# A change to a kernel

A Trainium2 kernel in raw Bass. Each change is traced through the code before it is run; then its result is given, and at the end why.

## The inputs

The reference program's inputs, by name, type and shape:

~~~text
L0_attn_x: float32 [2, 1024, 128]
L0_attn_in_proj_w: float32 [512, 128]
L0_attn_conv_w: float32 [256, 1, 4]
L0_attn_conv_b: float32 [256]
L0_attn_x_proj_w: float32 [96, 256]
L0_attn_dt_proj_w: float32 [256, 64]
L0_attn_dt_proj_b: float32 [256]
L0_attn_A_log: float32 [256, 16]
L0_attn_Dp: float32 [256]
L0_attn_out_proj_w: float32 [128, 256]
L0_ffn_weight: float32 [128, 128]
L0_ffn_bias: float32 [128]
L1_attn_A_log: float32 [16]
L1_attn_B: float32 [16, 128]
L1_attn_C: float32 [128, 16]
L1_attn_D: float32 [128]
L1_attn_W_delta: float32 [128, 128]
L1_attn_b_delta: float32 [128]
L1_ffn_Wr: float32 [128, 8]
L1_ffn_norm_w: float32 [8, 128]
L1_ffn_Wg: float32 [8, 128, 256]
L1_ffn_Wu: float32 [8, 128, 256]
L1_ffn_Wd: float32 [8, 256, 128]
L1_ffn_f_norm: float32 [128]
L1_ffn_fWg: float32 [128, 64]
L1_ffn_fWu: float32 [128, 64]
L1_ffn_fWd: float32 [64, 128]
~~~

## The kernel

This version passes the check below. Parts that the changes do not touch are left out, as marked.

~~~python
from contextlib import ExitStack
import concourse.bass as bass
from concourse import mybir
F32 = mybir.dt.float32
F32R = mybir.dt.float32r
F16 = mybir.dt.float16
BF16 = mybir.dt.bfloat16
F8 = mybir.dt.float8e4
U32 = mybir.dt.uint32
ALU = mybir.AluOpType
ACT = mybir.ActivationFunctionType
AX = mybir.AxisListType
P = 128
BATCH, LENGTH = 2, 1024
TOKENS = BATCH * LENGTH
CHUNK = 512
BLOCKS = CHUNK // P
CHUNKS = TOKENS // CHUNK
PER_BATCH = LENGTH // CHUNK
HALVES = 2
INNER = HALVES * P
STATE = 16
RANK = 64
TAPS = 4
EXPERTS = 8
HIDDEN = 256
SIDE = 64
# ... lines 28 to 36 stand in the diff
PARAMS = {
    "ident": P, "conv_w": HALVES * TAPS, "conv_b": HALVES, "dt_b": HALVES, "a_log": HALVES * STATE,
    "skip": HALVES, "in_x": HALVES * P, "in_res": INNER, "x_proj": HALVES * 96, "dt_proj": INNER,
    "out_proj": HALVES * P, "ffn_w": P, "ffn_b": P, "l1_b": STATE, "l1_c": P, "l1_d": 1, "l1_delta": P,
    "l1_delta_b": 1, "l1_a_log": 1, "router": EXPERTS, "norm_w": EXPERTS, "f_norm": 1,
    "side_g": SIDE, "side_u": SIDE, "side_d": P, "before": P, "index": EXPERTS,
}
AT, _n = {}, 0
for _k, _w in PARAMS.items():
    AT[_k] = (_n, _w)
# ... lines 47 to 53 stand in the diff
        "step": tuple(n - 0.75 for n in STEP),
        "fin": (35.5,),
        "pre 1": (-15.5, -15, -14.5, -14, -13.25, -13.25, -13.25, -13.25),
# ... lines 57 to 64 stand in the diff
        "down": (25.25, 25.75, 26.75, 28.25, 29.25, 29.75, 30.75, 31.25, 32),
        "pre 1": (-15.5, -15, -14.5, -14.25, -14, -14, -13.25, -13.25),
        "tail 3": (17.5, 18.5, 19.1, 19.25, 20.35, 20.5, 20.75, 21.5, 22.25, 22.75, 23, 23, 23.5, 23.85, 24.25, 24.75),
        "gate 3": (24, 24, 24.75, 26.75, 27.75, 28.5, 28.5, 29.25, 30.25),
        "up 3": (24.5, 25.25, 25.5, 26.5, 28, 28.5, 29.5, 30, 30.75),
        "down 3": (25.25, 25.75, 26.5, 28, 29, 29.5, 30.5, 31, 31.5),
# ... lines 71 to 77 stand in the diff
        "split": (-13.26, 0.2, 2.1, 4, 5.9, 7.8, 9.7, 11.6),
        "pre 1": (-15.5, -15, -14.25, -14.25, -13.75, -13.5, -13.25, -13.25),
        "tail 3": (17.5, 18, 18.75, 19.1, 20.1, 20.5, 20.5, 21.25, 22.25, 22.25, 22.25, 22.5, 23.5, 23.85, 24.25, 24.75),
# ... lines 81 to 96 stand in the diff
        "fin": (33, 33.5),
        "split": (1.2, 3.1, 5, 6.9, 8.8, 10.7, 12.6, 14.5),
        "delta 1": (-11.25,),
        "tail 3": (17.5, 18.5, 18.75, 19.1, 20.1, 20.5, 20.5, 21.5, 22.25, 22.75, 23, 23, 23.5, 23.85, 24.25, 24.75),
        "join 3": (24.5, 25.25, 25.5, 27.5, 28.25, 28.75, 29.75, 30.75, 31.25),
        "accum 3": (26, 26.75, 27, 28.5, 29.5, 30, 31, 31.5, 32.5),
    },
}
class Marks:
    def __init__(self, sem, names):
        self.sem, self.names = sem, names.split()
        assert len(set(self.names)) == len(self.names)
    def done(self, c, name):
        return c * len(self.names) + self.names.index(name) + 1
def build(nc, x_t, params, w_gate, w_up, w_down, bc_dram, out):
    with ExitStack() as ctx:
        def sb(name, shape, dt=F32):
            return ctx.enter_context(nc.sbuf_tensor(name, shape, dt))
        def bank(name):
            return ctx.enter_context(nc.psum_tensor(name, [P, 512], F32))
        def sem(name):
            return ctx.enter_context(nc.semaphore(name))
# ... lines 119 to 122 left out
        ident = par_of("ident")
        conv_w, conv_b, dt_b = par_of("conv_w"), par_of("conv_b"), par_of("dt_b")
        skip = par_of("skip")
        in_x = par_of("in_x").rearrange("p (h m) -> p h m", h=HALVES)
        in_res = par_of("in_res")
        x_proj = par_of("x_proj").rearrange("p (h m) -> p h m", h=HALVES)
# ... lines 129 to 131 left out
        w_in = {k: [sb(f"{k}{part}", [P, EXPERTS, HIDDEN], F32R) for part in range(2)] for k in ("wg", "wu")}
        wd = sb("wd", [P, EXPERTS, 2, P])
        conv_proj = sb("conv_proj", [P, HALVES, TAPS, P])
        skip_diag = sb("skip_diag", [P, HALVES, P])
        decay_rate = sb("decay_rate", [P, HALVES, STATE])
# ... lines 137 to 142 left out
        before = sb("before", [P, P], BF16)
        ones = sb("ones", [P, P], BF16)
        eps = sb("eps", [P, 2])
        side_g = sb("side_g", [P, SIDE])
        side_u = sb("side_u", [P, SIDE])
        gelu = sb("gelu", [P, GROUP, 2, CHUNK])
        hidden = sb("hidden", [P, 2, 2, CHUNK])
# ... lines 150 to 153 left out
        conv_diag = sp_relu[:, :, :].rearrange("p h (k d) -> p h k d", k=TAPS)
        ffn_t, ffn_t2, ffn_t3, ffn_big = (acc[:, i, :] for i in range(4))
        w_loaded = {"wg": gelu[:, 0:2, :, :].rearrange("p r f (e n) -> p (r f e) n", n=HIDDEN),
                    "wu": hidden[:, :, :, :].rearrange("p r f (e n) -> p (r f e) n", n=HIDDEN)}
        l1_ln = l1_abs = gelu[:, 0, 0, :]
        l1_exp = gelu[:, 0, 1, :]
        l1_relu = gelu[:, 1, 0, :]
# ... lines 161 to 167 stand in the diff
        sp_exp = sb("sp_exp", [P, HALVES, CHUNK])
# ... lines 169 to 179 stand in the diff
        var_log = sb("var_log", [P, BLOCKS])
        rstd = sb("rstd", [P, BLOCKS])
        shift = sb("shift", [P, BLOCKS])
        x1_bias = sb("x1_bias", [P, BLOCKS, P])
        x1_q = sb("x1_q", [P, CHUNK], F8)
        ffn_out = sb("ffn_out", [P, BLOCKS, P], F16)
        r2 = x2 = x1_bias
# ... lines 187 to 194 left out
        hn_t = sb("hn_t", [P, CHUNK])
        hn_parts = [sb(f"hn_part{part}", [P, CHUNK], F32R) for part in range(2)]
# ... lines 197 to 215 left out
        net_weight = sb("net_weight", [P, BLOCKS, NETS])
        weight, overflow = net_weight[:, :, 0:EXPERTS], net_weight[:, :, EXPERTS]
# ... lines 218 to 220 left out
        moments4 = sb("moments4", [P, BLOCKS, 2])
        var_log4 = sb("var_log4", [P, BLOCKS])
# ... lines 223 to 238 stand in the diff
        loaded_gate = sem("loaded_gate")
        loaded_up = sem("loaded_up")
# ... lines 241 to 243 left out
        setup_dve = Marks(sem("setup_dve"), "diag zero skip_diag rate ones clip small_a clip_half half_a "
                          "big small mask diff mix cast before l1_diag side_g side_u")
        setup_act = Marks(sem("setup_act"), "a_exp l1_exp conv0 conv1")
        setup_pe = Marks(sem("setup_pe"), "conv0 conv1")
        split_act = sem("split_act")
        split_dve = sem("split_dve")
        pre_pe = Marks(sem("pre_pe"), "conv0 conv1 res0 res1 low dt0 dt1")
        skip_pe = sem("skip_pe")
        pre_act = Marks(sem("pre_act"), "u0 u1 gate0 gate1 low abs0 relu0 abs1 relu1 exp0 exp1 ln0 ln1")
# ... lines 253 to 271 stand in the diff
        gelu_act = sem("gelu_act")
        up_pe = sem("up_pe")
        hidden_dve = sem("hidden_dve")
        down_pe = sem("down_pe")
        acc_dve = sem("acc_dve")
        fin_act = Marks(sem("fin_act"), "l rstd result")
        fin_dve = Marks(sem("fin_dve"), "st mo sh")
        def after(eng, marks, c, name):
            eng.wait_ge(marks.sem, marks.done(c, name))
        def tokens(c):
# ... lines 282 to 287 stand in the diff
            places = PLACES[engine]
            order = sorted((STATE * c + at, c, i, k) for i, kind in enumerate(parts)
                           for c in range(1 if kind == "split" else CHUNKS)
                           for k, at in enumerate(places.get(f"{kind} {c}", places[kind])))
            for i in range(len(parts)):
                mine = [(c, k) for _, c, j, k in order if j == i]
                assert mine == sorted(mine)
            kinds = list(parts.values())
            for _, c, i, k in order:
                kinds[i](c, k)
        block = ctx.enter_context(nc.Block())
        @block.sync
        def _(sp):
            sp.dma_start(par[:, 0:FIRST_COLS], params[:, 0:FIRST_COLS]).then_inc(loaded_first, 16)
            for c in range(CHUNKS):
                b, t0 = tokens(c)
                sp.dma_start(x_in[:, b, TAPS - 1 + t0:TAPS - 1 + t0 + CHUNK],
                             x_t[:, c * CHUNK:(c + 1) * CHUNK]).then_inc(loaded_x[c], 16)
                if c == 0:
                    sp.dma_start(par[:, FIRST_COLS:], params[:, FIRST_COLS:]).then_inc(loaded_rest, 16)
            sp.dma_start(w_loaded["wg"], w_gate).then_inc(loaded_gate, 16)
# ... lines 309 to 340 stand in the diff
                             result[:, :, :]).then_inc(stored, 16)
            run("sync", pre=pre, step=step, fin=fin)
            sp.wait_ge(stored, 16 * CHUNKS)
        @block.tensor
        def _(pe):
            mm, turn = nc.tensor.matmul, nc.tensor.transpose
            def setup():
# ... lines 348 to 354 stand in the diff
                    return
                q = c % 2
                b, t0 = tokens(c)
                bank_ = pre_bank(c, k)
                if k < 2:
                    if c == 0 and k == 0:
                        after(pe, setup_act, 0, "conv1")
# ... lines 362 to 369 stand in the diff
                                  start=(tap == 0), stop=(tap == TAPS - 1))
                elif k < 4:
                    if c:
                        after(pe, pre_act, c, ("u0", "u1")[k - 2])
                    last = mm(bank_[:, :], block_of(in_res, k - 2), x_in[:, b, TAPS - 1 + t0:TAPS - 1 + t0 + CHUNK],
                              start=True, stop=True)
# ... lines 376 to 408 stand in the diff
                if k == 0:
# ... lines 410 to 419 stand in the diff
                                      start=False, stop=(j == BLOCKS - 1 and h == 1))
                    last.then_inc(tail_pe.sem, 1)
                if k == 2:
                    after(pe, tail_act, c, "x1")
                    for j in range(BLOCKS):
                        last = turn(block_of(ps_g[1][:, :], j), x1[:, j, :], ident)
# ... lines 426 to 431 stand in the diff
                if k == 5:
                    after(pe, tail_act, c, "x2")
                    for j in range(BLOCKS):
                        last = turn(block_of(ps_g[0][:, :], j), x2[:, j, :], ident)
                    last.then_inc(tail_pe.sem, 1)
                if k == 6:
                    after(pe, tail_act, c, "x2t")
                    mm(ps_u[0][:, :], par_of("l1_delta"), x2_t[:, :], start=True, stop=True).then_inc(tail_pe.sem, 1)
                    mm(ps_u[1][0:STATE, :], par_of("l1_b"), x2_t[:, :], start=True, stop=True).then_inc(tail_pe.sem, 1)
                if k == 7:
                    after(pe, tail_dve, c, "sp")
                    mm(ps_g[1][0:STATE, :], mean_w[:, :], l1_sp[:, :], start=True, stop=True).then_inc(tail_pe.sem, 1)
# ... lines 444 to 456 left out
                if k == 12:
                    after(pe, tail_act, c, "hnt")
                    for j in range(BLOCKS):
                        last = mm(ps_g[1][:, j * EXPERTS:(j + 1) * EXPERTS], hn_t[:, j * P:(j + 1) * P],
                                  par_of("router"), start=True, stop=True)
# ... lines 462 to 471 stand in the diff
                        for i in range(j):
# ... lines 473 to 485 stand in the diff
                    if c == 0:
# ... lines 487 to 510 stand in the diff
                if e == 0:
                    after(pe, tail_dve, c, "late")
                elif c < LAST or e > 1:
                    pe.wait_ge(acc_dve, m - (c == LAST))
                for j in range(BLOCKS):
                    for f in range(2 if e < EXPERTS else 1):
# ... lines 517 to 526 left out
        def _(act):
            def do(marks, out_, in_, func, **kw):
                nc.scalar.activation(out_, in_, func, **kw).then_inc(marks.sem, 1)
            def copy(marks, out_, in_, **kw):
                nc.scalar.copy(out_, in_, **kw).then_inc(marks.sem, 1)
            def setup():
                act.wait_ge(loaded_first, 16)
                act.wait_ge(pool_const, 3)
                do(setup_act, decay_rate[:, :, :], par_of("a_log").rearrange("p (h n) -> p h n", h=HALVES), ACT.Exp)
                act.wait_ge(loaded_rest, 16)
# ... lines 537 to 551 stand in the diff
                        after(act, tail_pe, c - 2, "r1")
                    do(pre_act, res_gate[:, q, k - 2, :], pre_bank(c, k)[:, :], ACT.Silu)
                    if k == 3:
                        nc.scalar.preload_act_table_set(EXP_LN)
                elif k == 4:
# ... lines 557 to 567 left out
                else:
                    for h in range(HALVES):
                        after(act, pre_act, c, f"abs{h}")
                        do(pre_act, sp_exp[:, h, :], sp_abs[:, h, :], ACT.Exp, scale=-1.0)
                    for h in range(HALVES):
                        after(act, pre_act, c, f"exp{h}")
                        do(pre_act, sp_ln[:, h, :], sp_exp[:, h, :], ACT.Ln, bias=1.0)
            def split(c, e):
                for kind, loaded in (("wg", loaded_gate), ("wu", loaded_up)):
# ... lines 577 to 596 stand in the diff
                do(marks, out_, log, ACT.Exp, scale=-0.5)
            def normalise(marks, out_, of, scales, shifts):
                for j in range(BLOCKS):
                    last = nc.scalar.activation(out_[:, j, :], of(j), ACT.Identity,
                                                bias=shifts[:, j:j + 1], scale=scales[:, j:j + 1])
                last.then_inc(marks.sem, 1)
            def tail(c, k):
# ... lines 604 to 659 left out
            def gate(c, e):
                m = NETS * c + e
                rows = P if e < EXPERTS else SIDE
                for f in range(2 if e < EXPERTS else 1):
                    inc = 1 if e < EXPERTS else 2
# ... lines 665 to 671 stand in the diff
                if k == 0:
# ... lines 673 to 680 left out
            run("scalar", pre=pre, split=split, step=step, tail=tail, gate=gate, fin=fin)
        @block.gpsimd
        def _(pool):
# ... lines 684 to 721 stand in the diff
            def do(marks, ins):
                ins.then_inc(marks.sem, 1)
# ... lines 724 to 758 left out
                do(setup_dve, v.tensor_copy(before[:, :], par_of("before")))
                do(setup_dve, v.scalar_tensor_tensor(l1_diag[:, :], ident, par_of("l1_d"), ident, ALU.mult, ALU.add))
                do(setup_dve, v.tensor_scalar(side_g[:, :], par_of("side_g"), par_of("f_norm"), None, ALU.mult))
                do(setup_dve, v.tensor_scalar(side_u[:, :], par_of("side_u"), par_of("f_norm"), None, ALU.mult))
                v.memset(picked_before[:, :], 0.0)
                v.memset(picked_sum[:, :], 0.0)
            def split(c, e):
                norm = par_of("norm_w")[:, e:e + 1]
                for i, (kind, loaded) in enumerate((("wg", loaded_gate), ("wu", loaded_up))):
                    high, low_part = (x[:, e, :] for x in w_in[kind])
                    dve.wait_ge(loaded, 16)
                    dve.wait_ge(split_act, 2 * e + i + 1)
                    v.scalar_tensor_tensor(low_part, w_loaded[kind][:, e, :], norm, high, ALU.mult,
                                           ALU.subtract).then_inc(split_dve, 1)
# ... lines 773 to 779 stand in the diff
                for h in range(HALVES):
                    own(pre_dve, c, f"t{h}")
                    do(pre_dve, v.tensor_tensor(delta[:, q, h, :], sp_exp[:, h, :], delta[:, q, h, :], ALU.subtract))
                for h in range(HALVES):
                    own(pre_dve, c, f"a{h}")
                    do(pre_dve, v.tensor_tensor(delta[:, q, h, :], delta[:, q, h, :], sp_relu[:, h, :], ALU.add))
                for h in range(HALVES):
# ... lines 787 to 811 stand in the diff
                do(marks, last)
# ... lines 813 to 816 left out
            def layer_norm_shift(marks, act_marks, c, r, means, scales, shifts):
                after(dve, act_marks, c, r)
                do(marks, v.scalar_tensor_tensor(shifts[:, :], means, -1.0, scales[:, :], ALU.mult, ALU.mult))
            def each(ap):
# ... lines 821 to 830 stand in the diff
                if k == 2:
                    layer_norm_shift(tail_dve, tail_act, c, "rstd1", moments[:, :, 0], rstd, shift)
                if k == 4:
                    after(dve, tail_act, c, "ffn")
                    after(dve, tail_pool, c, "bias")
                    do(tail_dve, v.tensor_tensor(r2[:, :, :], ffn_out[:, :, :], x1_bias[:, :, :], ALU.add))
# ... lines 837 to 851 left out
                if k == 8:
# ... lines 853 to 855 left out
                    first = c % PER_BATCH == 0
# ... lines 857 to 931 left out
            def join(c, e):
                m = NETS * c + e
                rows = P if e < EXPERTS else SIDE
                inc = 1 if e < EXPERTS else 2
                if m >= 2:
                    dve.wait_ge(down_pe, m - 1)
# ... lines 938 to 944 stand in the diff
                dve.wait_ge(down_pe, m + 1)
                if e:
                    dve.wait_ge(acc_dve, m)
# ... lines 948 to 952 left out
                last.then_inc(acc_dve, 1)
            def fin(c, k):
                if k == 0:
                    dve.wait_ge(acc_dve, NETS * (c + 1))
# ... lines 957 to 962 left out
                    do(fin_dve, last)
# ... lines 964 to 970 stand in the diff
    from concourse.bass_utils import run_bass_kernel_spmd
# ... lines 972 to 1016 left out
    ins.append(nc.dram_tensor("bc_dram", (2, 2 * STATE, CHUNK), F32, kind="Internal").ap())
# ... lines 1018 to 1021 left out
~~~

## The check

Each version is built for the chip and then run in the instruction-level simulator with its race detector on. The run must end, and the outputs must be finite and agree with the reference within bounds. A version can fail by a data race, a semaphore race, a deadlock, NaN or inf, wrong values, a read of memory that it has not written, or a refusal by the build. The simulator fills memory that was never written with NaN and refuses most reads of bytes that still belong to an earlier tile. The race detector takes semaphore waits and drains, with what follows from them, as order. Queue order serves between TensorE's matmuls and transposes, except in the row-tile case below; on another engine it does not order a compute instruction's write after an earlier compute instruction's read, whatever the distance. It also counts as data races, when nothing orders them, two engines on one PSUM bank and 32-partition quadrant, reads included; two matmuls from different row tiles of one tiling mode into one bank and quadrant; and two Pool instructions in which different Q7 cores both read or both write the same 16 partitions, the cores being counted from each operand's start partition. A wait on an engine's compute instruction covers its earlier compute instructions. Most reads of SBUF or PSUM bytes last written under another tensor's name are refused, padding included.

## Change 1, to the kernel above

~~~diff
--- before.py
+++ after.py
@@ -28,9 +28,12 @@
 CAPACITY = 512
 LN_EPS = 1e-5
 RMS_EPS = 1e-6
-RING = 5
-STEPS = CHUNKS * STATE
-LEAD = 2
+UNITS = HALVES * STATE
+STEPS = CHUNKS * UNITS
+RING = 3
+DRIVES = 5
+PRODUCTS = 5
+ROWS = 4
 GROUP = 3
 NETS = EXPERTS + 1
 EXP_LN = "natural_log_exp_and_others"
@@ -47,7 +50,7 @@
     _n += _w
 PARAM_COLS = _n
 FIRST_COLS = AT["out_proj"][0]
-STEP = tuple(range(STATE))
+STEP = tuple(k / HALVES for k in range(UNITS))
 PLACES = {
     "sync": {
         "pre": (-15.5, -15, -14.75, -12.25, -11.25, -11.25, -11.25, -11),
@@ -57,8 +60,8 @@
     },
     "tensor": {
         "pre": (-15.5, -14.75, -14.5, -14.5, -14, -14, -13.5, -13.25),
-        "skip": (0.85,),
-        "finish": (3.5, 5.5, 7.5, 9.5, 11.5, 14.5, 15.5, 16.6),
+        "skip": (0.85, 8.85),
+        "finish": tuple(n + 1.3 for n in STEP),
         "tail": (17.5, 18.5, 19.1, 19.25, 20.25, 20.35, 20.5, 21.5, 22.25, 22.75, 23, 23, 23.5, 23.85, 24.25, 24.75),
         "gate": (24, 24, 24.5, 26.5, 28, 28.75, 29.25, 29.5, 30.25),
         "up": (24.5, 25.25, 25.75, 27.25, 28.25, 28.75, 29.75, 30.25, 31.25),
@@ -71,7 +74,7 @@
     },
     "scalar": {
         "pre": (-15.5, -15, -14.5, -14.5, -13.75, -13.5, -13.25, -13.25),
-        "step": tuple(n - 1.5 for n in STEP),
+        "step": tuple(n - 0.7 for n in STEP),
         "tail": (17.5, 18, 18.75, 19.1, 19.5, 20, 20.1, 21.25, 22.25, 22.25, 22.25, 22.5, 23.5, 23.85, 24.25, 24.75),
         "gate": (24, 24.5, 24.75, 26.5, 28, 28.75, 29.25, 29.5, 30.25),
         "fin": (32.5, 33),
@@ -81,16 +84,16 @@
         "gate 3": (24, 24.5, 25, 26.75, 27.75, 28.5, 28.5, 29.25, 30.25),
     },
     "gpsimd": {
-        "du": (-2.5,),
+        "du": (-2.6, 6.4),
         "step": tuple(n - 1.5 for n in STEP),
         "tail": (17, 18, 19.35, 19.5, 20.5, 20.5, 20.6, 21.5, 22.25, 22.75, 23, 23, 23.5, 23.85, 24.25, 24.75),
-        "pair": (2.8, 4.8, 6.55, 8.8, 10.3, 12.3, 14.3, 15.8),
         "tail 3": (18, 19, 19.35, 19.5, 20.5, 20.6, 21, 21.5, 22.25, 22.75, 23, 23, 23.5, 23.85, 24.25, 24.75),
     },
     "vector": {
         "delta": (-11.5,),
         "step": STEP,
-        "finish": (1.75, 2.75, 3.5, 4.5, 5.5, 6.5, 7.5, 8.5, 8.5, 9.5, 11.5, 12.5, 13.5, 14.5, 15.5, 16.2),
+        "finish": tuple(n + 0.75 for n in STEP),
+        "gated": (9.1, 17.1),
         "tail": (17.5, 18.5, 18.75, 19.1, 20, 20.1, 20.5, 21.5, 22.25, 22.75, 23, 23, 23.5, 23.85, 24.25, 24.75),
         "join": (25, 25.75, 26.25, 27.75, 28.5, 29, 30, 31, 31.75),
         "accum": (26, 26.75, 27.25, 28.75, 29.75, 30.25, 31.25, 31.75, 33),
@@ -161,7 +164,7 @@
         l1_sp = l1_t = gelu[:, 1, 1, :]
         l1_step, l1_decay = gelu[0:STATE, 2, 0, :], gelu[0:STATE, 2, 1, :]
         l1_drive = hidden[0:STATE, 1, 0, :]
-        u = sb("u", [P, HALVES, CHUNK])
+        u = sb("u", [P, 2, HALVES, CHUNK])
         res_gate = sb("res_gate", [P, 2, HALVES, CHUNK])
         low = sb("low", [RANK + 2 * STATE, 2, CHUNK])
         sp_abs = sb("sp_abs", [P, HALVES, CHUNK])
@@ -169,11 +172,10 @@
         sp_ln = sp_abs
         delta = sb("delta", [P, 2, HALVES, CHUNK])
         du = sb("du", [P, HALVES, CHUNK])
-        b_row = sb("b_row", [P, 2, 2, CHUNK])
-        c_row = sb("c_row", [P, 2, 2, CHUNK])
-        decay = sb("decay", [P, RING, HALVES, CHUNK])
-        drive = sb("drive", [P, RING, HALVES, CHUNK])
-        state, product = drive, decay
+        b_row = sb("b_row", [P, ROWS, 2, CHUNK])
+        c_row = sb("c_row", [P, ROWS, 2, CHUNK])
+        drive = sb("drive", [P, DRIVES, CHUNK])
+        product = sb("product", [P, PRODUCTS, CHUNK])
         carry = sb("carry", [P, HALVES, STATE])
         stats = sb("stats", [P, BLOCKS, 6])
         moments = sb("moments", [P, BLOCKS, 2])
@@ -223,16 +225,24 @@
         rstd4 = sb("rstd4", [P, BLOCKS])
         shift4 = sb("shift4", [P, BLOCKS])
         result = sb("result", [P, BLOCKS, P])
-        ps_pre = bank("ps_pre")
-        ps_y = [bank("ps_y0"), bank("ps_y1")]
+        ps_y = bank("ps_y")
+        ps_state = [bank(f"ps_state{i}") for i in range(RING)]
         ps_g = [bank("ps_g0"), bank("ps_g1")]
         ps_u = [bank("ps_u0"), bank("ps_u1")]
-        ps_acc = bank("ps_acc")
+        ps_acc = ps_u[1]
+        LAST = CHUNKS - 1
+        net_banks = [ps_u[0], *ps_g]
         def pre_bank(c, k):
-            return (*ps_g, *ps_u, ps_acc, ps_pre, ps_g[0])[k] if c == 0 else (ps_pre, ps_acc)[k % 2]
-        LAST = CHUNKS - 1
+            return (*ps_g, *ps_u, *ps_state)[k] if c == 0 else (ps_u[0], ps_g[0])[k % 2]
+        def banks_of(c):
+            return [*net_banks, *ps_state] if c == LAST else net_banks
+        def net_place(e, kind, f):
+            return 4 * e + 2 * (kind == "wu") + f if e < EXPERTS else 4 * e + (kind == "wu")
+        def net_bank(c, e, kind, f):
+            banks = banks_of(c)
+            return banks[net_place(e, kind, f) % len(banks)]
         def out_bank(c, e):
-            return ps_pre if c == LAST and e % 2 else ps_acc
+            return ps_y if c == LAST and e % 2 else ps_acc
         loaded_first = sem("loaded_first")
         loaded_x = [sem(f"loaded_x{c}") for c in range(CHUNKS)]
         loaded_rest = sem("loaded_rest")
@@ -253,19 +263,19 @@
         pre_dve = Marks(sem("pre_dve"), "t0 t1 a0 a1 b0 b1 delta0 delta1")
         du_pool = sem("du_pool")
         rows_out = sem("rows_out")
-        b_in = [sem(f"b_in{i}") for i in range(2)]
-        c_in = [sem(f"c_in{i}") for i in range(2)]
+        b_in = [sem(f"b_in{i}") for i in range(ROWS)]
+        c_in = [sem(f"c_in{i}") for i in range(ROWS)]
         decay_act = sem("decay_act")
         drive_pool = sem("drive_pool")
         state_dve = sem("state_dve")
         carry_dve = sem("carry_dve")
         product_dve = sem("product_dve")
-        pair_pool = sem("pair_pool")
         y_pe = sem("y_pe")
+        gated_dve = sem("gated_dve")
         tail_pe = Marks(sem("tail_pe"), "r1 x1t ffn x2t dlt bx mean r3 hnt logits counts")
         tail_act = Marks(sem("tail_act"), "l1 rstd1 x1 x1q ffn l2 rstd2 x2 x2t abs exp relu ln step decay "
                          "l3 rstd3 l4 rms hn hnt hi x3 exps acc")
-        tail_dve = Marks(sem("tail_dve"), "yg0 yg1 st1 mo1 sh1 r2 st2 mo2 sh2 t a b sp drive scan st3 mo3 vr msq sh3 inv s3 "
+        tail_dve = Marks(sem("tail_dve"), "st1 mo1 sh1 r2 st2 mo2 sh2 t a b sp drive scan st3 mo3 vr msq sh3 inv s3 "
                          "f3 lo lg top cen tot tinv probs sort where wf p1 p2 picked late over kept w0 w wsum xw red psum pbef")
         tail_pool = Marks(sem("tail_pool"), "bias")
         gate_pe = sem("gate_pe")
@@ -282,6 +292,9 @@
             return c // PER_BATCH, c % PER_BATCH * CHUNK
         def block_of(ap, j):
             return ap[:, j * P:(j + 1) * P]
+        def carries(g):
+            c, k = divmod(g, UNITS)
+            return c // PER_BATCH * UNITS + k + 1
         def blocks_of(ap):
             return ap.rearrange("p (j d) -> p j d", j=BLOCKS)
         def run(engine, **parts):
@@ -309,32 +322,34 @@
             sp.dma_start(w_loaded["wu"], w_up).then_inc(loaded_up, 16)
             sp.dma_start(wd[:], w_down).then_inc(loaded_down, 16)
             def pair(m, ring, arrived, row, used):
-                c, n = divmod(2 * m, STATE)
-                if m >= 2:
-                    sp.wait_ge(used, 2 * (m - 2) + 2)
-                if n == 0:
+                c, r = divmod(m, UNITS // 2)
+                n = 2 * r % STATE
+                if m >= ROWS:
+                    sp.wait_ge(used, 2 * (m - ROWS) + 2)
+                if r == 0:
                     sp.wait_ge(rows_out, 16 * (c + 1))
-                sp.dma_start(ring[:, m % 2, :, :],
-                             bc_dram[c % 2, None, row + n:row + n + 2, :].broadcast_to([P, 2, CHUNK])).then_inc(arrived[m % 2], 16)
+                sp.dma_start(ring[:, m % ROWS, :, :],
+                             bc_dram[c % 2, None, row + n:row + n + 2, :].broadcast_to([P, 2, CHUNK])).then_inc(arrived[m % ROWS], 16)
             def pre(c, k):
                 if k == 4:
                     after(sp, pre_act, c, "low")
                     if c >= 2:
-                        for i in range(2):
-                            sp.wait_ge(b_in[i], 16 * STATE // 4 * (c - 1))
-                            sp.wait_ge(c_in[i], 16 * STATE // 4 * (c - 1))
+                        for i in range(ROWS):
+                            sp.wait_ge(b_in[i], 16 * (UNITS // 2 // ROWS) * (c - 1))
+                            sp.wait_ge(c_in[i], 16 * (UNITS // 2 // ROWS) * (c - 1))
                     sp.dma_start(bc_dram[c % 2], low[RANK:RANK + 2 * STATE, c % 2, :]).then_inc(rows_out, 16)
-            def step(c, n):
-                g = c * STATE + n
+            def step(c, k):
+                g = c * UNITS + k
                 if g == 0:
-                    pair(0, b_row, b_in, 0, drive_pool)
-                    pair(0, c_row, c_in, STATE, product_dve)
-                    pair(1, b_row, b_in, 0, drive_pool)
+                    for m in range(ROWS - 1):
+                        pair(m, b_row, b_in, 0, drive_pool)
+                        if m < ROWS - 2:
+                            pair(m, c_row, c_in, STATE, product_dve)
                 if g % 2 == 0:
-                    if g + 2 < STEPS:
-                        pair(g // 2 + 1, c_row, c_in, STATE, product_dve)
-                    if g + 4 < STEPS:
-                        pair(g // 2 + 2, b_row, b_in, 0, drive_pool)
+                    if g // 2 + ROWS - 2 < STEPS // 2:
+                        pair(g // 2 + ROWS - 2, c_row, c_in, STATE, product_dve)
+                    if g // 2 + ROWS - 1 < STEPS // 2:
+                        pair(g // 2 + ROWS - 1, b_row, b_in, 0, drive_pool)
             def fin(c, k):
                 after(sp, fin_act, c, "result")
                 sp.dma_start(out[c * CHUNK:(c + 1) * CHUNK, :].rearrange("(j t) d -> t j d", j=BLOCKS),
@@ -348,7 +363,7 @@
                 after(pe, setup_dve, 0, "diag")
                 for h in range(HALVES):
                     for k in range(TAPS):
-                        last = mm(block_of(ps_y[h][:, :], k), in_x[:, h, :], conv_diag[:, h, k, :], start=True, stop=True)
+                        last = mm(block_of((ps_y, ps_acc)[h][:, :], k), in_x[:, h, :], conv_diag[:, h, k, :], start=True, stop=True)
                     last.then_inc(setup_pe.sem, 1)
             def pre(c, k):
                 if k == 7:
@@ -362,8 +377,9 @@
                         after(pe, setup_dve, 0, "zero")
                     if c and k == 0:
                         after(pe, pre_act, c - 1, "relu1")
-                    if c > 2 and k == 1:
-                        pe.wait_ge(acc_dve, NETS * (c - 2))
+                    if c > 2 and k == 0:
+                        pe.wait_ge(gelu_act, 2 * NETS * (c - 2))
+                        pe.wait_ge(hidden_dve, 2 * NETS * (c - 2))
                     pe.wait_ge(loaded_x[c], 16)
                     for tap in range(TAPS):
                         last = mm(bank_[:, :], conv_proj[:, k, tap, :], x_in[:, b, t0 + tap:t0 + tap + CHUNK],
@@ -376,33 +392,24 @@
                 elif k == 4:
                     after(pe, pre_act, c, "gate0" if c else "u1")
                     for h in range(HALVES):
-                        last = mm(bank_[0:RANK + 2 * STATE, :], x_proj[:, h, :], u[:, h, :],
+                        last = mm(bank_[0:RANK + 2 * STATE, :], x_proj[:, h, :], u[:, q, h, :],
                                   start=(h == 0), stop=(h == 1))
                 else:
                     h = k - 5
                     after(pe, pre_act, c, "low")
                     last = mm(bank_[:, :], dt_proj[0:RANK, h * P:(h + 1) * P], low[0:RANK, q, :], start=True, stop=True)
                 last.then_inc(pre_pe.sem, 1)
-            def skip_in(c, k):
-                if c == 0:
+            def skip_in(c, h):
+                if c == 0 and h == 0:
                     after(pe, setup_dve, 0, "skip_diag")
                     after(pe, pre_act, 0, "u1")
-                else:
-                    after(pe, tail_dve, c - 1, "yg1")
-                for h in range(HALVES):
-                    last = mm(ps_y[h][:, :], skip_diag[:, h, :], u[:, h, :], start=True, stop=False)
-                last.then_inc(skip_pe, 1)
-            def finish(c, n):
-                g = c * STATE + 2 * n + 1
-                if c:
-                    pe.wait_ge(pair_pool, (g - STATE) // 2 + 1)
-                for step in (g,) if c else (g - 1, g):
-                    if c == 0:
-                        pe.wait_ge(product_dve, step + 1)
-                    for h in range(HALVES):
-                        last = mm(ps_y[h][:, :], ident, product[:, step % RING, h, :], start=False,
-                                  stop=(step % STATE == STATE - 1))
-                last.then_inc(y_pe, 1)
+                elif c or h:
+                    pe.wait_ge(gated_dve, c * HALVES + h)
+                mm(ps_y[:, :], skip_diag[:, h, :], u[:, c % 2, h, :], start=True, stop=False).then_inc(skip_pe, 1)
+            def finish(c, k):
+                g = c * UNITS + k
+                pe.wait_ge(product_dve, g + 1)
+                mm(ps_y[:, :], ident, product[:, g % PRODUCTS, :], start=False, stop=(k % STATE == STATE - 1)).then_inc(y_pe, 1)
             def tail(c, k):
                 q = c % 2
                 b, t0 = tokens(c)
@@ -410,10 +417,11 @@
                     if c:
                         pe.wait_ge(hidden_dve, 2 * NETS * c)
                         pe.wait_ge(gelu_act, 2 * NETS * c)
+                        pe.wait_ge(acc_dve, NETS * c)
                     for j in range(BLOCKS):
                         t = TAPS - 1 + t0 + j * P
                         mm(block_of(ps_u[1][:, :], j), x_in[:, b, t:t + P], ident, start=(j == 0), stop=False)
-                    after(pe, tail_dve, c, "yg1")
+                    pe.wait_ge(gated_dve, HALVES * (c + 1))
                     for j in range(BLOCKS):
                         for h in range(HALVES):
                             last = mm(block_of(ps_u[1][:, :], j), res_gate[:, q, h, j * P:(j + 1) * P], out_proj[:, h, :],
@@ -426,6 +434,8 @@
                     last.then_inc(tail_pe.sem, 1)
                 if k == 3:
                     after(pe, tail_act, c, "x1q")
+                    if c + 2 < CHUNKS:
+                        after(pe, pre_act, c + 2, "relu1")
                     for j in range(BLOCKS):
                         last = mm(block_of(ps_u[0][:, :], j), x1_q[:, j * P:(j + 1) * P], ffn_q[:, :], start=True, stop=True)
                     last.then_inc(tail_pe.sem, 1)
@@ -462,10 +472,6 @@
                     last.then_inc(tail_pe.sem, 1)
                 if k == 14:
                     after(pe, tail_dve, c, "picked")
-                    if c:
-                        pe.wait_ge(acc_dve, NETS * c)
-                    if c + 2 < CHUNKS:
-                        after(pe, pre_act, c + 2, "relu0")
                     for j in range(BLOCKS):
                         o = ps_acc[:, j * EXPERTS:(j + 1) * EXPERTS]
                         mm(o, before[:, :], picked[:, j, :], start=True, stop=False)
@@ -473,13 +479,22 @@
                             mm(o, ones[:, :], picked[:, i, :], start=False, stop=False)
                         last = mm(o, ones[:, :], picked_before[:, :], start=False, stop=True)
                     last.then_inc(tail_pe.sem, 1)
-            def layer_in(banks, kind, e, f):
+            def room(c, e, kind, f):
+                place = net_place(e, kind, f) - len(banks_of(c))
+                if place < 0:
+                    return
+                was, i = divmod(place, 4)
+                m = NETS * c + was
+                if i < 2:
+                    pe.wait_ge(gelu_act, 2 * m + i + 1)
+                else:
+                    pe.wait_ge(hidden_dve, 2 * m + i - 1)
+            def layer_in(c, kind, e, f):
                 for i, (wp, hp) in enumerate(((0, 0), (0, 1), (1, 0))):
-                    last = mm(banks[f][:, :], w_in[kind][wp][:, e, f * P:(f + 1) * P], hn_parts[hp][:, :],
+                    last = mm(net_bank(c, e, kind, f)[:, :], w_in[kind][wp][:, e, f * P:(f + 1) * P], hn_parts[hp][:, :],
                               start=(i == 0), stop=(i == 2))
                 return last
             def gate(c, e):
-                m = NETS * c + e
                 if e == 0:
                     after(pe, tail_dve, c, "lg")
                     after(pe, tail_act, c, "x3")
@@ -487,24 +502,23 @@
                         pe.wait_ge(split_dve, 2 * EXPERTS)
                         after(pe, setup_dve, 0, "side_u")
                         pe.wait_ge(loaded_down, 16)
+                    if c == LAST:
+                        pe.wait_ge(product_dve, STEPS)
                 if e == EXPERTS:
-                    pe.wait_ge(gelu_act, 2 * m)
-                    mm(ps_g[0][0:SIDE, :], side_g[:, :], hn_t[:, :], start=True, stop=True).then_inc(gate_pe, 2)
+                    room(c, e, "wg", 0)
+                    mm(net_bank(c, e, "wg", 0)[0:SIDE, :], side_g[:, :], hn_t[:, :], start=True, stop=True).then_inc(gate_pe, 2)
                     return
                 for f in range(2):
-                    if e:
-                        pe.wait_ge(gelu_act, 2 * (m - 1) + f + 1)
-                    layer_in(ps_g, "wg", e, f).then_inc(gate_pe, 1)
+                    room(c, e, "wg", f)
+                    layer_in(c, "wg", e, f).then_inc(gate_pe, 1)
             def up(c, e):
-                m = NETS * c + e
                 if e == EXPERTS:
-                    pe.wait_ge(hidden_dve, 2 * m)
-                    mm(ps_u[0][0:SIDE, :], side_u[:, :], hn_t[:, :], start=True, stop=True).then_inc(up_pe, 2)
+                    room(c, e, "wu", 0)
+                    mm(net_bank(c, e, "wu", 0)[0:SIDE, :], side_u[:, :], hn_t[:, :], start=True, stop=True).then_inc(up_pe, 2)
                     return
                 for f in range(2):
-                    if e:
-                        pe.wait_ge(hidden_dve, 2 * (m - 1) + f + 1)
-                    layer_in(ps_u, "wu", e, f).then_inc(up_pe, 1)
+                    room(c, e, "wu", f)
+                    layer_in(c, "wu", e, f).then_inc(up_pe, 1)
             def down(c, e):
                 m = NETS * c + e
                 pe.wait_ge(hidden_dve, 2 * m + 2)
@@ -537,15 +551,15 @@
                 do(setup_act, l1_rate[:, :], par_of("l1_a_log")[0:STATE, :], ACT.Exp)
                 for h in range(HALVES):
                     after(act, setup_pe, 0, f"conv{h}")
-                    copy(setup_act, conv_proj[:, h, :, :], ps_y[h][:, :].rearrange("p (k d) -> p k d", k=TAPS))
+                    copy(setup_act, conv_proj[:, h, :, :], (ps_y, ps_acc)[h][:, :].rearrange("p (k d) -> p k d", k=TAPS))
             def pre(c, k):
                 q = c % 2
                 if k < 2:
                     after(act, pre_pe, c, f"conv{k}")
-                    if c and k == 0:
-                        act.wait_ge(du_pool, c)
-                        act.wait_ge(skip_pe, c)
-                    do(pre_act, u[:, k, :], pre_bank(c, k)[:, :], ACT.Silu, bias=conv_b[:, k:k + 1])
+                    if c >= 2 and k == 0:
+                        act.wait_ge(du_pool, HALVES * (c - 1))
+                        act.wait_ge(skip_pe, HALVES * (c - 1))
+                    do(pre_act, u[:, q, k, :], pre_bank(c, k)[:, :], ACT.Silu, bias=conv_b[:, k:k + 1])
                 elif k < 4:
                     after(act, pre_pe, c, f"res{k - 2}")
                     if c >= 2 and k == 2:
@@ -577,20 +591,20 @@
                     act.wait_ge(loaded, 16)
                     nc.scalar.mul(w_in[kind][0][:, e, :], w_loaded[kind][:, e, :],
                                   par_of("norm_w")[:, e:e + 1]).then_inc(split_act, 1)
-            def step(c, n):
-                g = c * STATE + n
+            def step(c, k):
+                g = c * UNITS + k
+                h, n = divmod(k, STATE)
                 if n == 0:
-                    after(act, pre_dve, c, "delta1")
+                    after(act, pre_dve, c, f"delta{h}")
                 if g == 0:
                     after(act, setup_dve, 0, "rate")
                 old = g - RING
-                if old >= STATE and old % 2 == 0:
-                    act.wait_ge(pair_pool, (old - STATE) // 2 + 1)
-                elif old >= 0:
-                    act.wait_ge(y_pe, old // 2 + 1)
-                for h in range(HALVES):
-                    nc.scalar.activation(decay[:, g % RING, h, :], delta[:, c % 2, h, :], ACT.Exp,
-                                         scale=decay_rate[:, h, n:n + 1]).then_inc(decay_act, 1)
+                if old >= 0:
+                    act.wait_ge(product_dve, old + 1)
+                    if old // UNITS % PER_BATCH == 0:
+                        act.wait_ge(carry_dve, carries(old))
+                nc.scalar.activation(ps_state[g % RING][:, :], delta[:, c % 2, h, :], ACT.Exp,
+                                     scale=decay_rate[:, h, n:n + 1]).then_inc(decay_act, 1)
             def rsqrt(marks, c, log, log_name, in_, eps_, out_):
                 do(marks, log, in_, ACT.Ln, bias=eps_)
                 after(act, marks, c, log_name)
@@ -665,7 +679,7 @@
                     act.wait_ge(gate_pe, 2 * m + f + inc)
                     if m >= GROUP:
                         act.wait_ge(hidden_dve, 2 * (m - GROUP) + 2)
-                    nc.scalar.activation(gelu[0:rows, m % GROUP, f, :], ps_g[f][0:rows, :], ACT.Gelu).then_inc(gelu_act, inc)
+                    nc.scalar.activation(gelu[0:rows, m % GROUP, f, :], net_bank(c, e, "wg", f)[0:rows, :], ACT.Gelu).then_inc(gelu_act, inc)
                 if e % GROUP == GROUP - 1 and (c < LAST or e == EXPERTS):
                     nc.scalar.preload_act_table_set(EXP_LN)
             def fin(c, k):
@@ -684,38 +698,29 @@
             nc.gpsimd.memset(eps[:, 0:1], LN_EPS).then_inc(pool_const, 1)
             nc.gpsimd.memset(mean_w[:, :], 1.0 / P).then_inc(pool_const, 1)
             nc.gpsimd.memset(eps[:, 1:2], RMS_EPS).then_inc(pool_const, 1)
-            def make_du(c, k):
-                after(pool, pre_dve, c, "delta1")
+            def make_du(c, h):
+                after(pool, pre_dve, c, f"delta{h}")
                 if c:
-                    pool.wait_ge(drive_pool, STATE * c)
-                nc.gpsimd.tensor_tensor(du[:, :, :], delta[:, c % 2, :, :], u[:, :, :], ALU.mult).then_inc(du_pool, 1)
-            def step(c, n):
-                g = c * STATE + n
+                    pool.wait_ge(drive_pool, UNITS * (c - 1) + STATE * (h + 1))
+                nc.gpsimd.tensor_tensor(du[:, h, :], delta[:, c % 2, h, :], u[:, c % 2, h, :], ALU.mult).then_inc(du_pool, 1)
+            def step(c, k):
+                g = c * UNITS + k
+                h, n = divmod(k, STATE)
+                m = g // 2
                 if n == 0:
-                    pool.wait_ge(du_pool, c + 1)
-                pool.wait_ge(b_in[g // 2 % 2], 16 * (g // 4 + 1))
-                if g >= RING:
-                    pool.wait_ge(product_dve, g - RING + 1)
-                    cc, nn = divmod(g - RING, STATE)
-                    if cc % PER_BATCH == 0:
-                        pool.wait_ge(carry_dve, (cc // PER_BATCH) * STATE + nn + 1)
-                nc.gpsimd.tensor_tensor(drive[:, g % RING, :, :], du[:, :, :],
-                                        b_row[:, g // 2 % 2, n % 2:n % 2 + 1, :].broadcast_to([P, HALVES, CHUNK]),
+                    pool.wait_ge(du_pool, HALVES * c + h + 1)
+                pool.wait_ge(b_in[m % ROWS], 16 * (m // ROWS + 1))
+                if g >= DRIVES:
+                    pool.wait_ge(state_dve, g - DRIVES + 1)
+                nc.gpsimd.tensor_tensor(drive[:, g % DRIVES, :], du[:, h, :], b_row[:, m % ROWS, n % 2, :],
                                         ALU.mult).then_inc(drive_pool, 1)
-            def pair_up(c, n):
-                g = c * STATE + 2 * n + 1
-                if c == 0:
-                    return
-                pool.wait_ge(product_dve, g + 1)
-                nc.gpsimd.tensor_tensor(product[:, g % RING, :, :], product[:, g % RING, :, :],
-                                        product[:, (g - 1) % RING, :, :], ALU.add).then_inc(pair_pool, 1)
             def tail(c, k):
                 if k == 2:
                     after(pool, tail_act, c, "x1")
                     nc.gpsimd.tensor_tensor(x1_bias[:, :, :], x1[:, :, :],
                                             par_of("ffn_b")[:, None, :].broadcast_to([P, BLOCKS, P]),
                                             ALU.add).then_inc(tail_pool.sem, 1)
-            run("gpsimd", du=make_du, step=step, pair=pair_up, tail=tail)
+            run("gpsimd", du=make_du, step=step, tail=tail)
         @block.vector
         def _(dve):
             v = nc.vector
@@ -773,7 +778,8 @@
             def make_delta(c, k):
                 q = c % 2
                 if c >= 2:
-                    dve.wait_ge(decay_act, 2 * STATE * (c - 1))
+                    dve.wait_ge(decay_act, UNITS * (c - 1))
+                    dve.wait_ge(du_pool, HALVES * (c - 1))
                 for h in range(HALVES):
                     after(dve, pre_act, c, f"exp{h}")
                     do(pre_dve, v.tensor_scalar(delta[:, q, h, :], sp_exp[:, h, :], 1.0, -1.0, ALU.add, ALU.add))
@@ -787,25 +793,33 @@
                     own(pre_dve, c, f"b{h}")
                     after(dve, pre_act, c, f"ln{h}")
                     do(pre_dve, v.tensor_tensor(delta[:, q, h, :], delta[:, q, h, :], sp_ln[:, h, :], ALU.add))
-            def step(c, n):
-                g = c * STATE + n
+            def step(c, k):
+                g = c * UNITS + k
+                h, n = divmod(k, STATE)
                 first = c % PER_BATCH == 0
                 dve.wait_ge(drive_pool, g + 1)
                 if not first:
-                    dve.wait_ge(carry_dve, (c // PER_BATCH) * STATE + n + 1)
-                for h in range(HALVES):
-                    dve.wait_ge(decay_act, 2 * g + h + 1)
-                    v.tensor_tensor_scan(state[:, g % RING, h, :], decay[:, g % RING, h, :], drive[:, g % RING, h, :],
-                                         0.0 if first else carry[:, h, n:n + 1], ALU.mult, ALU.add).then_inc(state_dve, 1)
-            def finish(c, n):
-                g = c * STATE + n
-                dve.wait_ge(state_dve, 2 * g + 2)
-                dve.wait_ge(c_in[g // 2 % 2], 16 * (g // 4 + 1))
-                v.tensor_tensor(product[:, g % RING, :, :], state[:, g % RING, :, :],
-                                c_row[:, g // 2 % 2, n % 2:n % 2 + 1, :].broadcast_to([P, HALVES, CHUNK]),
+                    dve.wait_ge(carry_dve, carries(g))
+                dve.wait_ge(decay_act, g + 1)
+                state = ps_state[g % RING]
+                v.tensor_tensor_scan(state[:, :], state[:, :], drive[:, g % DRIVES, :],
+                                     0.0 if first else carry[:, h, n:n + 1], ALU.mult, ALU.add).then_inc(state_dve, 1)
+            def finish(c, k):
+                g = c * UNITS + k
+                h, n = divmod(k, STATE)
+                m = g // 2
+                state = ps_state[g % RING]
+                dve.wait_ge(state_dve, g + 1)
+                if c % PER_BATCH == 0:
+                    v.tensor_copy(carry[:, h, n:n + 1], state[:, CHUNK - 1:CHUNK]).then_inc(carry_dve, 1)
+                dve.wait_ge(c_in[m % ROWS], 16 * (m // ROWS + 1))
+                if g >= PRODUCTS:
+                    dve.wait_ge(y_pe, g - PRODUCTS + 1)
+                v.tensor_tensor(product[:, g % PRODUCTS, :], state[:, :], c_row[:, m % ROWS, n % 2, :],
                                 ALU.mult).then_inc(product_dve, 1)
-                if c % PER_BATCH == 0:
-                    v.tensor_copy(carry[:, :, n:n + 1], state[:, g % RING, :, CHUNK - 1:CHUNK]).then_inc(carry_dve, 1)
+            def gated(c, h):
+                dve.wait_ge(y_pe, UNITS * c + STATE * (h + 1))
+                v.tensor_tensor(res_gate[:, c % 2, h, :], res_gate[:, c % 2, h, :], ps_y[:, :], ALU.mult).then_inc(gated_dve, 1)
             def layer_norm_stats(marks, c, of, st, mo):
                 for j in range(BLOCKS):
                     last = v.bn_stats(stats[:, j, :], of(j))
@@ -821,10 +835,6 @@
                 return ap[:, :, None].broadcast_to([P, BLOCKS, EXPERTS])
             def tail(c, k):
                 q = c % 2
-                if k == 0:
-                    dve.wait_ge(y_pe, STATE // 2 * (c + 1))
-                    for h in range(HALVES):
-                        do(tail_dve, v.tensor_tensor(res_gate[:, q, h, :], res_gate[:, q, h, :], ps_y[h][:, :], ALU.mult))
                 if k == 1:
                     after(dve, tail_pe, c, "r1")
                     layer_norm_stats(tail_dve, c, lambda j: block_of(ps_u[1][:, :], j), "st1", "mo1")
@@ -938,7 +948,8 @@
                 for f in range(2 if e < EXPERTS else 1):
                     dve.wait_ge(gelu_act, 2 * m + f + inc)
                     dve.wait_ge(up_pe, 2 * m + f + inc)
-                    v.tensor_tensor(hidden[0:rows, m % 2, f, :], gelu[0:rows, m % GROUP, f, :], ps_u[f][0:rows, :],
+                    v.tensor_tensor(hidden[0:rows, m % 2, f, :], gelu[0:rows, m % GROUP, f, :],
+                                    net_bank(c, e, "wu", f)[0:rows, :],
                                     ALU.mult).then_inc(hidden_dve, inc)
             def accum(c, e):
                 m = NETS * c + e
@@ -964,7 +975,7 @@
                 if k == 1:
                     layer_norm_shift(fin_dve, fin_act, c, "rstd", moments4[:, :, 0], rstd4, shift4)
             setup()
-            run("vector", delta=make_delta, split=split, step=step, finish=finish, tail=tail, join=join, accum=accum, fin=fin)
+            run("vector", delta=make_delta, split=split, step=step, finish=finish, gated=gated, tail=tail, join=join, accum=accum, fin=fin)
 def kernel(**inputs):
     import numpy as np
     import concourse.bacc as bacc
~~~

### Trace

1. The hunks, in order.
 - Constants: UNITS = 32, STEPS = 128, RING = 3, DRIVES = 5, PRODUCTS = 5, ROWS = 4. STEP becomes 0, 0.5, ..., 15.5.
 - PLACES: new `skip`, `finish`, `du` and `gated` positions. The tensor `gate` and `up` tuples are kept.
 - SBUF: `u` is doubled, `b_row` and `c_row` go to 4 slots, `decay` goes, `drive` becomes [5, 512], and `product` gets its own [5, 512].
 - PSUM: `ps_y`, `ps_state[0..2]`, `ps_g` x2, `ps_u` x2, with `ps_acc = ps_u[1]`. `pre_bank`, `net_bank` and `out_bank` are remapped.
 - Semaphores: four each of b_in and c_in, `gated_dve` added, `pair_pool` removed, yg0 and yg1 removed.
 - Sync: pairs over 4 slots.
 - Tensor: pre waits, skip and finish per half, tail waits, and `room` for the nets.
 - Scalar: decay goes into PSUM, and gelu reads `net_bank`.
 - Pool: du and drive per half; pair_up removed.
 - Vector: scan in place in PSUM, carry, product, gated; join reads `net_bank`.

2. Space. PSUM holds 1 + 3 + 2 + 2 = 8 banks, which is all of them. SBUF per partition: the old decay and drive took 20480 each, 40960 in all. The new bytes are drive 10240 + product 10240 + rows 2 x 8192 extra + u 4096 extra = 40960. The net change is 0, so space closes.

3. Operands. The scan takes `state[:, :]` from PSUM and `drive` from SBUF. The product takes PSUM `state` and SBUF `c_row`; gated takes SBUF `res_gate` and PSUM `ps_y`. Each has one PSUM tensor input, which is the limit the Trainium skill states in its PSUM page. All PSUM writes are fp32. Pool touches only `du`, `delta`, `u`, `drive` and `b_row`, all SBUF. Legal.

4. State ring. Can ACT overwrite a state still being read? At g = 3, old = 0: `act.wait_ge(product_dve, old + 1)` waits for 1. The product of g = 0 is its last reader, and the carry copy stands before it on the same engine. At g = 127, old = 124 and the wait is 125. The scan waits `decay_act, g + 1` and `drive_pool, g + 1`. Drive slot g % 5 is reused after `state_dve, g - DRIVES + 1`. The carry counts are 32 for chunk 0 and 32 for chunk 2; `carries` gives k + 1 in chunks 0 and 1, and 32 + k + 1 in chunks 2 and 3. The ring closes.

5. First use of the state banks. `pre_bank(0, 4..6)` are ps_state 0, 1 and 2. ACT reads them for low and abs/relu. Step 0 waits pre_dve delta0, which waits ln0, and ln0 stands after relu1 in the marks. The overwrite is therefore ordered.

6. Rows. `pair(m)` for m >= 4 waits `used` at 2(m-4)+2, the last of the two users of that slot. Arrival counts are 16(m//4 + 1). At g = 0 b pairs 0, 1, 2 then 3 go out, and c pairs 0, 1 then 2. The last are b 63 at g = 120 and c 63 at g = 122. The bc_dram rewrite at c = 2 waits 16 x 4 x 1 = 64 on each of the eight semaphores, all of chunk 0. Closed.

7. du, u and delta. du(c,0) at -2.6 precedes step(c,0) at -1.5, and du(c,1) at 6.4 precedes step(c,16) at 6.5. du(c,h) waits 32(c-1)+16(h+1) drives, the end of that half in chunk c-1. `u` slot reuse at c = 2 waits du_pool 2 and skip_pe 2. Delta reuse waits decay_act 32 and du_pool 2. Closed.

8. ps_y: can PE and DVE block each other here? PE: finish(c,15) at 8.8, skip(c,1) at 8.85, finish(c,16) at 9.3. skip(c,1) waits gated_dve 2c+1. DVE reaches gated(c,0) at 9.1. Before that it has scan 18 at 9.0, whose decay needs product 15 (8.25), and finish 16 at 8.75, whose y_pe count is 32c + 12. Nothing there needs PE work placed past 8.85. The chunk boundary (0.8, 0.85, 1.1, 1.3) works likewise. No cycle at this place.

9. Pre banks against the tail. pre(c >= 1) alternates ps_u[0] and ps_g[0]. Each reuse within a chunk's pre waits u0, u1, gate0 or low, which covers the earlier reader. Tail k = 3 writes ps_u[0] after `pre_act, c + 2, "relu1"`. pre(3,0) waits gelu_act 18 and hidden_dve 18, chunk 0's nets. Tail k = 0 waits `acc_dve, NETS * c` before reusing ps_acc. The reader of r3 lies partly in lines left out; that does not bear on what follows.

10. Net banks, chunk 0. `banks_of(0)` has 3 entries: ps_u[0], ps_g[0], ps_g[1]. The `net_place` numbers are: gate(0) 0 and 1, up(0) 2 and 3, gate(1) 4 and 5, up(1) 6 and 7. Is this the order in which PE issues them? PE's tables read `"gate": (24, 24, 24.5, ...)` and `"up": (24.5, 25.25, ...)`. The tensor table has only `gate 3` and `up 3` as overrides, so chunk 0 uses the defaults. `order = sorted(...)` gives gate(0,0) at 24, gate(0,1) at 24, then up(0,0) at 24.5. The issue order is places 0, 1, 4, 5, then 2, 3.

11. `room` for those. gate(0,0): places 0 and 1, minus 3 is negative, so no wait. gate(0,1), f = 0: 4 - 3 = 1, divmod gives (0, 1), so `gelu_act` >= 2. ACT meets this after gate(0,0). gate(0,1), f = 1: 5 - 3 = 2, divmod gives (0, 2), so `pe.wait_ge(hidden_dve, 2 * m + i - 1)` is hidden_dve >= 1.

12. Who can raise hidden_dve to 1? Only join increments it. The first is join(0,0), which waits `dve.wait_ge(up_pe, 2 * m + f + inc)` = up_pe >= 1. up_pe is raised only by `up`, and up(0,0) stands behind gate(0,1) on the same PE queue. PE waits for DVE, and DVE waits for a matmul PE has not reached. Could an earlier value satisfy it? hidden_dve starts at 0 and chunk 0 is the first chunk, so no.

13. Chunks 1 and 2 have the same tuples and the same 3 banks. Chunk 3 has 6 banks, so gate(3,1) places 4 and 5 need no room there. That does not help, since chunk 0 never gets past this wait.

14. Does anything fail earlier? Steps 4 to 9 found the new accesses that they follow before position 24 ordered by a wait. The down bank `ps_y` in chunk 3 follows `gated_dve` 8 in tail(3,0), but is never reached.

15. Weighing: the cycle gate(0,1) f = 1 -> hidden_dve 1 -> join(0,0) -> up_pe 1 -> up(0,0), behind gate(0,1), holds on every schedule, since it is fixed by the queue order. No race, space or operand fault was found ahead of it. The forecast is that the run stops with PE, DVE and then the others waiting for ever.

Verdict before the run: it deadlocks (chance of passing: 3 in 100).

### Result

The version deadlocked.

~~~text
DeadlockException: Deadlock detected!
simulate(): machine quiescent with 55 timeline(s) still parked — deadlock:
  core 0 I-186: parked on SemWait { wait: SyncWait { sync_type: semaphore, id: 134, ant_name: Some("product_dve"), wait_mode: sem_ge_imm, wait_value: Some(50), wait_reg: None }, receive_overhead_ns: 0 }
  core 0 I-2193: parked on SemWait { wait: SyncWait { sync_type: semaphore, id: 141, ant_name: Some("gate_pe"), wait_mode: sem_ge_imm, wait_value: Some(4), wait_reg: None }, receive_overhead_ns: 8 }
  core 0 I-3027: parked on SemWait { wait: SyncWait { sync_type: semaphore, id: 132, ant_name: Some("state_dve"), wait_mode: sem_ge_imm, wait_value: Some(51), wait_reg: None }, receive_overhead_ns: 35 }
[cut]
~~~

## Trying a fix

Steps 10 to 12 found it: gate_pe 4 is the Activation wait for gate(0,1) f = 1; state_dve 51 and product_dve 50 follow from the blocked join(0,0). The tensor tuples must follow net_place at every expert. The scalar gate(c,2) must also follow the decay at 24.8.

~~~diff
--- before.py
+++ after.py
@@ -64,6 +64,6 @@
         "finish": tuple(n + 1.3 for n in STEP),
         "tail": (17.5, 18.5, 19.1, 19.25, 20.25, 20.35, 20.5, 21.5, 22.25, 22.75, 23, 23, 23.5, 23.85, 24.25, 24.75),
-        "gate": (24, 24, 24.5, 26.5, 28, 28.75, 29.25, 29.5, 30.25),
-        "up": (24.5, 25.25, 25.75, 27.25, 28.25, 28.75, 29.75, 30.25, 31.25),
+        "gate": (24, 25, 25.5, 26.5, 28, 28.75, 29.25, 30, 30.5),
+        "up": (24.5, 25.25, 25.75, 27.25, 28.25, 28.85, 29.75, 30.25, 31.25),
         "down": (25.25, 25.75, 26.75, 28.25, 29.25, 29.75, 30.75, 31.25, 32),
         "pre 1": (-15.5, -15, -14.5, -14.25, -14, -14, -13.25, -13.25),
@@ -77,5 +77,5 @@
         "step": tuple(n - 0.7 for n in STEP),
         "tail": (17.5, 18, 18.75, 19.1, 19.5, 20, 20.1, 21.25, 22.25, 22.25, 22.25, 22.5, 23.5, 23.85, 24.25, 24.75),
-        "gate": (24, 24.5, 24.75, 26.5, 28, 28.75, 29.25, 29.5, 30.25),
+        "gate": (24, 24.85, 25.35, 26.5, 28, 28.75, 29.25, 29.5, 30.25),
         "fin": (32.5, 33),
         "split": (-13.26, 0.2, 2.1, 4, 5.9, 7.8, 9.7, 11.6),
~~~

In chunks 0 to 2 every gate now follows the previous up, so room waits only for work already issued. The scalar gate(c,2) waits through PE for join(c,1) at 25.75, behind the scan at 25.5 whose decay stands at 24.8; 25.35 lets it pass. Chunk 3, with six banks, orders already. No space changes. Left-out waits of the late tail, or a race in the unreached chunks, remain the risk. Chance of passing: 77 in 100.

The patched version passed the check.

The pass shows in the simulator that the tensor and scalar edits together are enough; the patched version was not run on a chip. "Chunk 3, with six banks, orders already" holds only in that each `room` wait there needs work already issued: the places do not rise, since gate(3,1) at 24 precedes up(3,0) at 24.5 and up(3,3) at 26.5 precedes gate(3,3) at 26.75. It cures the cycle and gives up the early issue of gate(c,1) ahead of up(c,0); renumbering `net_place` in issue order, with `room` to match, is another place for a fix, not tried here. The scalar edit was not tested alone. "follow from the blocked join(0,0)" is too sure: DVE may stop at tail(0,15), whose lines are left out.

## Why change 1 failed

`room` assumes that PE has already issued the work `len(banks_of(c))` places back, and whatever its reader needs. The order of the tuples must keep this rule: a wait must not depend on work behind it in its own queue. Before the change `ps_g` served gate and `ps_u` served up, so gate(0,1) waited only for `gelu_act`. The Trainium skill says matmuls start in program order and only weight loads are pulled ahead, so a chip would hang too (not run).

The trace in hindsight. The forecast was right, and steps 11 and 12 decided it. Step 10 is false in "has only `gate 3` and `up 3` as overrides": the tensor table also holds `pre 1`, `tail 3` and `down 3`; none touches chunk 0's nets. Its order also leaves out gate(0,2), which ties with up(0,0) at 24.5; the PE `run` line that settles the tie is not printed, and the cycle holds either way. Steps 10 to 12 also miss that PE's tail(0,14), the `counts` matmuls at 24.25, stands behind gate(0,1), so DVE may stop before it reaches join(0,0). The trace does not check the scalar `gate` tuple: gate(c,2) at 24.75 stood ahead of the decay at 24.8 that DVE needs before join(c,1), a second cycle that no run showed. Step 3 is too narrow in "Pool touches only": Pool also touches `x1`, `x1_bias`, `par`, `eps` and `mean_w`, in instructions that the change leaves as they were. Step 5 takes the low, abs and relu reads from left-out lines, and step 9 admits the same for r3. The patched version leaves the new rings, rows and `ps_y` waits as they are, which settles the doubts of steps 4 to 8 for the simulator.

To carry over. When buffers of two kinds of work are merged into one ring numbered by a formula, check for each slot wait that the work it needs does not stand behind it in the same queue, nor behind another queue's wait on it.
